# A change to a kernel

A Trainium2 kernel in raw Bass. Each change is traced through the code before it is run; then its result is given, and at the end why.

## The inputs

From the reference program:

~~~python
kernel_name = 'mk_flamingo_gated_d2_seqx_r4_02be8a'
~~~

The reference program's inputs, by name, type and shape:

~~~text
x: float32 [4, 512, 256]
ctx_1024: float32 [4, 64, 256]
g_xattn: float32 [2]
g_ffn: float32 [2]
L0_xattn_Wq: float32 [256, 256]
L0_xattn_Wk: float32 [256, 256]
L0_xattn_Wv: float32 [256, 256]
L0_xattn_Wo: float32 [256, 256]
L0_ffn_gate_w: float32 [8, 256]
L0_ffn_W1: float32 [8, 256, 1024]
L0_ffn_b1: float32 [8, 1024]
L0_ffn_W2: float32 [8, 1024, 256]
L0_ffn_b2: float32 [8, 256]
L0_ffn_sW1: float32 [256, 1024]
L0_ffn_sb1: float32 [1024]
L0_ffn_sW2: float32 [1024, 256]
L0_ffn_sb2: float32 [256]
L1_xattn_Wq: float32 [256, 256]
L1_xattn_bq: float32 [256]
L1_xattn_Wk: float32 [256, 256]
L1_xattn_bk: float32 [256]
L1_xattn_Wv: float32 [256, 256]
L1_xattn_bv: float32 [256]
L1_xattn_ln_gamma: float32 [256]
L1_xattn_ln_beta: float32 [256]
L1_ffn_Wr: float32 [256, 8]
L1_ffn_W1: float32 [8, 256, 1024]
L1_ffn_b1: float32 [8, 1024]
L1_ffn_W2: float32 [8, 1024, 256]
L1_ffn_b2: float32 [8, 256]
~~~

## The kernel

This version passes the check below. Parts that the changes do not touch are left out, as marked.

~~~python
from contextlib import ExitStack
import numpy as np
import concourse.bass as bass
from concourse import mybir
F32 = mybir.dt.float32
F16 = mybir.dt.float16
BF16 = mybir.dt.bfloat16
I32 = mybir.dt.int32
U8 = mybir.dt.uint8
ACT = mybir.ActivationFunctionType
ALU = mybir.AluOpType
AX = mybir.AxisListType.X
P = 128
B, S, D = 4, 512, 256
SC, H, DH = 64, 16, 16
E, F = 8, 1024
T = B * S
TT = T // P
TB = S // P
DC = D // P
FC = F // P
HP = H // 2
SHARED = E
ROUTED = (2 * T + E * (P - 1)) // P
W_SCALE = 64.0
ROW = 2 * D + 6
M_W2, M_DW, M_E1 = range(3)
EPS = 1e-5
SLOT = 4 * 2048
SRING = 4
RAW = 2
RAW1 = RAW + 4
def constants():
# ... lines 34 to 48 left out
    at, where = 0, {}
# ... lines 50 to 53 left out
CONST, WHERE = constants()
# ... lines 55 to 61 left out
def build(nc, a, const, out):
    with ExitStack() as ctx:
        def sb(name, shape, dt):
            return ctx.enter_context(nc.sbuf_tensor(name, shape, dt))
        def sem(name):
            return ctx.enter_context(nc.semaphore(name))
# ... lines 68 to 73 left out
        weights = sb("weights", [P, E + 1, SLOT], F16)
# ... lines 75 to 79 left out
        def cst(name):
            at, n = WHERE[name]
            return const_early[:, at:at + n] if at < EARLY else const_sb[:, at - EARLY:at - EARLY + n]
        ident = cst("ident")
# ... lines 84 to 88 left out
        gate_cols = sb("gate_cols", [P, 2, DC, E], F32)
# ... lines 90 to 127 left out
        work = sb("work", [P, 4096], F32)
        xln = work[:, 0:2048].rearrange("p (k t d) -> p k t d", k=2, t=TB)
        xlnT = work[:, 2048:4096].rearrange("p (k c s) -> p k c s", k=2, c=DC)
# ... lines 131 to 134 left out
        s_hid = work[:, 1024:2048].rearrange("p (k s) -> p k s", k=2)
        s_pair = work[:, 2048:4096].bitcast(F16).rearrange("p (k l s) -> p k l s", k=SRING, l=2)
        row_arena = sb("row_arena", [P, TT * ROW // 2], F32)
        rows_out = row_arena[:, :].bitcast(F16).rearrange("p (t r) -> p t r", t=TT)
        row_words = row_arena[:, :].bitcast(I32).rearrange("p (t r) -> p t r", t=TT)
        rows_meta = row_arena[:, :].rearrange("p (t r) -> p t r", t=TT)[:, :, D:D + 3]
        ctx_in = row_arena[:, 0:512].rearrange("p (t d) -> p t d", t=2)
        ctxT2 = row_arena[:, 1024:2048].rearrange("p (c b m) -> p c b m", c=DC, b=B)
        k_pair = row_arena[:, 2088:3112].bitcast(F16).rearrange("p (l c b m) -> p l c b m", l=2, c=DC, b=B)
        v_pair = row_arena[:, 3112:4136].bitcast(F16).rearrange("p (l b d) -> p l b d", l=2, b=B)
        x_pair = work[:, :].bitcast(F16).rearrange("p (b l c s) -> p b l c s", b=B, l=2, c=DC)
        att = weights[:, 6:8, :].rearrange("p e w -> p (e w)").bitcast(F32)
        prob_pair = att[:, 0:4096].bitcast(F16).rearrange("p (h l s) -> p h l s", h=HP, l=2)
        xln0 = work[:, 2048:4096].rearrange("p (k t d) -> p k t d", k=2, t=TB)
# ... lines 149 to 152 left out
        o_pair = [att[:, at:at + 1024].bitcast(F16).rearrange("p (l c s) -> p l c s", l=2, c=DC) for at in (7168, 5120)]
        pre = weights[:, 4:6, :].rearrange("p e w -> p (e w)").bitcast(F32)
# ... lines 155 to 163 left out
        few = weights[0:2 * E + 1 + E + DC, 3, :].bitcast(F32)[:, 0:F]
        FEW_B1, FEW_GATE, FEW_BQ = (0, E + 1), 2 * E + 1, 3 * E + 1
        few_count = [FEW_BQ + DC] + [FEW_BQ] * (DC - 1) + [FEW_GATE] * (FC - DC)
        kvm_out = att[:, 0:2048]
        kvb_out = att[:, 2048:3072]
        scratch = [weights[:, e, :].bitcast(F32) for e in (E - 1, SHARED)]
# ... lines 170 to 184 stand in the diff
        def turn_ps(s):
            return s_ps if s == 0 else tp_ps
        def normed(s):
            return xln0[:, s, :, :] if s < 2 else xln[:, s % 2, :, :]
        y_ps = bank[6:8]
        s_h_ps, s_y_ps = bank[0:2], bank[2:6]
# ... lines 191 to 197 stand in the diff
        g_ready = sem("g_ready")
        var_ready, rstd_ready = sem("var_ready"), sem("rstd_ready")
        dve_step = sem("dve_step")
        pe_setup, dve_setup, act_setup = sem("pe_setup"), sem("dve_setup"), sem("act_setup")
        kv_stored = sem("kv_stored")
        ln_done, tp_done, xlnT_ready, xlnT_used = sem("ln_done"), sem("tp_done"), sem("xlnT_ready"), sem("xlnT_used")
        x_hi, x_pair_ready = sem("x_hi"), sem("x_pair_ready")
        q_done, q_hi, q_ready = sem("q_done"), sem("q_hi"), sem("q_ready")
        score_done, prob_done, prob_hi = sem("score_done"), sem("prob_done"), sem("prob_hi")
        prob_lo = [sem(f"prob_lo{k}") for k in range(2)]
        o_done, o_hi, o_ready = sem("o_done"), sem("o_hi"), sem("o_ready")
        attended, beta_ready, beta_added = sem("attended"), sem("beta_ready"), sem("beta_added")
        proj_done, x_updated = sem("proj_done"), sem("x_updated")
# ... lines 211 to 216 stand in the diff
        rows_hi, rows_lo = sem("rows_hi"), sem("rows_lo")
        x_stored = [[sem(f"x_stored{n}_{b}") for b in range(B)] for n in range(2)]
        s_turned, s_xT_ready, s_up_done, s_gelu_done = sem("s_turned"), sem("s_xT_ready"), sem("s_up_done"), sem("s_gelu_done")
        s_hi_done, s_down_done = sem("s_hi_done"), sem("s_down_done")
        s_lo_done = sem("s_lo_done")
        s_biased, s_added = sem("s_biased"), sem("s_added")
        words_ready, hot_ready, table_done = (sem(n) for n in ("words_ready", "hot_ready", "table_done"))
        rows_stored = [sem(f"rows_stored{n}") for n in range(2)]
        b2_in = [sem(f"b2_in{n}") for n in range(2)]
        x_back = [sem(f"x_back{b}") for b in range(B)]
        out_stored = sem("out_stored")
        def per_layer(name):
            return [sem(f"{name}_{n}") for n in range(2)]
# ... lines 230 to 238 left out
        unit_count = [2 * 2 * (E + 1), 2 * 2 * E]
        def unit(n, u):
            e, m, half = u // 4, (u // 2) % 2, u % 2
            if n == 0:
                e = (SHARED, *range(E))[e]
            return e, m, half
        def split_to(n, u, low):
            e, m, half = unit(n, u)
            if m == 0:
                at = 2048 * low + 1024 * half
                return weights[:, e, at:at + 1024].rearrange("p (g d) -> p g d", d=D)
            at = 4096 + 2048 * half
            return weights[:, e, at:at + 2048].rearrange("p (f l d) -> p f l d", f=FC // 2, l=2)[:, :, low, :]
        def unit_no(n, u):
# ... lines 253 to 276 stand in the diff
            eng.wait_ge(split_lo[0], len(halves) - pools)
            if pools:
                eng.wait_ge(split_lo[1], pools)
        class BlockAddress:
            def __init__(self, name, at, count, stationary):
                self.reg = nc.tensor.alloc_register(name)
                self.start = weights_at + (2 * (count - 1) if stationary else 0)
                self.at, self.count = 2 * at, count
            def point(self, expert_at):
                nc.tensor.reg_alu(self.reg, expert_at, self.start + self.at, ALU.add)
            def block(self, count=None):
                value = bass.RuntimeValue.of_register_unchecked(
                    self.reg, min_val=self.start + self.at, max_val=self.start + self.at + 2 * SLOT * (E - 1),
                    guaranteed_mod_val=0, out_of_modulus=2)
                return weight_bytes[:, bass.ds(value - self.start, 2 * (count or self.count))].bitcast(F16)
        def tile_loop(eng, n, body):
            assert ROUTED % 2 == 1
# ... lines 294 to 305 left out
            return nc.s_assert_within(e, 0, E - 1, skip_runtime_bounds_check_because="route() clamps the experts to 0 .. E - 1")
        ATTENTION_SPLITS = 4 * 4
        def attention_splits(b, h):
# ... lines 309 to 315 stand in the diff
            return [ATTENTION_SPLITS + i for i, m in enumerate(shared_split_blocks) if first <= m < end]
        def attend0_src(w):
            return a[("L0_xattn_Wq", "L0_xattn_Wk", "L0_xattn_Wv", "L0_xattn_Wo", "L1_xattn_Wq", "L1_xattn_Wk",
                      "L1_xattn_Wv")[w]]
        x_rows = a["x"].rearrange("b s d -> (b s) d")
        def batch_of(rows, b):
            return rows[b * S:(b + 1) * S, :].rearrange("(t p) d -> p t d", p=P)
        @block.sync
        def _(sp):
# ... lines 325 to 338 left out
            sp.dma_start(gate_cols[:, 1, :, :], a["L1_ffn_Wr"].rearrange("(c p) e -> p c e", p=P)).then_inc(in_few, 16)
# ... lines 340 to 348 left out
                load_w(w, in_w1)
            def load_unit(n, u):
                if n == 0 and 4 <= u < AHEAD:
# ... lines 352 to 363 stand in the diff
                else:
                    src = a[f"L{n}_ffn_W{m + 1}"][e, :, :]
                if m == 0:
                    sp.dma_start(raw_at(n, u).rearrange("p g d -> p (g d)"), src[half * P:half * P + P, :]).then_inc(in_raw[raw_no(n, u)], 16)
                else:
                    sp.dma_start(raw_at(n, u), src[half * F // 2:(half + 1) * F // 2, :].rearrange("(f p) d -> p f d", p=P))\
                      .then_inc(in_raw[raw_no(n, u)], 16)
# ... lines 371 to 375 left out
            for u in range(AHEAD + RAW):
                load_unit(0, u)
# ... lines 378 to 382 left out
            for u in range(AHEAD + RAW, 26):
                load_unit(0, u)
            def store_rows(n):
                sp.wait_ge(words_ready, n + 1)
                sp.wait_ge(rows_lo, B * (n + 1))
                sp.dma_start(token_rows[n].rearrange("(t p) r -> p t r", p=P), row_words).then_inc(rows_stored[n], 16)
            def store_x(n, b, ready, count):
                sp.wait_ge(ready, count)
# ... lines 391 to 393 left out
                    sp.wait_ge(x_stored[n][b], 16)
                sp.dma_start(b2_rows[:, :, :], a[f"L{n}_ffn_b2"].partition_broadcast(P)).then_inc(b2_in[n], 16)
            def load_ahead():
# ... lines 397 to 402 stand in the diff
                sp.dma_start(gamma, a["L1_xattn_ln_gamma"].partition_broadcast(P)).then_inc(late_in, 16)
                sp.dma_start(beta, a["L1_xattn_ln_beta"].partition_broadcast(P)).then_inc(late_in, 16)
                sp.dma_start(ones_row, const[0:1, LATE:LATE + P]).then_inc(late_in, 16)
                for u in range(RAW1):
                    sp.wait_ge(rowT_done[0], 6 + 2 * u)
                    load_unit(1, u)
            store_rows(0)
            for u in range(26, 28):
                load_unit(0, u)
# ... lines 412 to 414 left out
            for u in range(28, unit_count[0]):
                load_unit(0, u)
            for b in range(2, B):
                store_x(0, b, s_added, TB * (b + 1))
            biases(0)
            load_ahead()
# ... lines 421 to 432 stand in the diff
            sp.wait_ge(out_stored, 16)
        @block.gpsimd
        def _(pool):
# ... lines 436 to 440 left out
            def reciprocal_roots(first, count):
                for i in range(first, first + count):
                    pool.wait_ge(var_ready, i + 1)
                    nc.gpsimd.tensor_tensor(ln_rstd[:, i % 2, :], ln_rstd[:, i % 2, :], minus_half[:, :], ALU.pow).then_inc(rstd_ready, 1)
            def rows(s):
                b = s % B
# ... lines 447 to 452 stand in the diff
            def gather(n, j, k):
                if at_least(j, 2):
                    pool.wait_ge(rowT_done[n], j - 1)
# ... lines 456 to 468 left out
            def ffn_rows(n):
                def add(j, k):
# ... lines 471 to 476 left out
                    nc.gpsimd.indirect_dma_start(
                        out=x_sum[n], out_offset=bass.IndirectOffsetOnAxis(ap=add_now[:, k:k + 1], axis=0),
                        in_=y_sb[:, k, :], in_offset=None, compute_op=ALU.add).then_inc(added[n], 16)
                def body(j, q, k, last):
# ... lines 481 to 486 left out
                    if at_least(j, 2):
                        add(j - 2, k)
                tile_loop(pool, n, body)
                for j in (ROUTED - 2, ROUTED - 1):
                    add(j, j % 2)
                pool.wait_ge(row_in[1][n], 16 * ((ROUTED + 1) // 2))
            def split(n, u):
                pool.wait_ge(scaled, sum(by_pool(n, v) for v in range(u + 1)))
                nc.gpsimd.tensor_tensor(split_to(n, u, 1), raw_at(n, u), split_to(n, u, 0), ALU.subtract).then_inc(split_lo[1], 1)
            def probs_low(n):
                pool.wait_ge(prob_hi, n + 1)
                h = n % HP
                nc.gpsimd.tensor_tensor(prob_pair[:, h, 1, :], probs[:, n % 2, :], prob_pair[:, h, 0, :], ALU.subtract).then_inc(prob_lo[1], 1)
            reciprocal_roots(0, 2)
            for b in range(B):
                reciprocal_roots(b + 2, 1)
                for h in range(1, HP, 2):
                    probs_low(HP * b + h)
                if b >= 2:
                    rows(b + 2)
            reciprocal_roots(6, 2)
            rows(6)
            rows(7)
            for m in range(B * FC):
                shared_low(m)
                if m == 26:
                    first_rows(0)
            ffn_rows(0)
# ... lines 515 to 535 stand in the diff
        def _(pe):
            expert_at = [pe.alloc_register(f"expert_at{k}") for k in range(2)]
            w1_at = [[[BlockAddress(f"w1_at{f}_{c}_{l}", 2048 * l + 1024 * c + P * f, P, True) for l in range(2)]
                      for c in range(DC)] for f in range(FC)]
            w2_at = [BlockAddress(f"w2_at{f}", 4096 + 2 * D * f, 2 * D, False) for f in range(FC)]
            pe.wait_ge(in_const, 32)
            pe.wait_ge(in_ctx, 16)
            for c in range(DC):
                for t in range(2):
                    m = nc.tensor.transpose(bank[6][:, c * D + t * P:c * D + t * P + P], ctx_in[:, t, c * P:c * P + P], ident)
            m.then_inc(pe_setup, 1)
            def weight_turned(i, w):
                for c in range(DC):
                    for o in range(DC):
                        m = nc.tensor.transpose(bank[i][:, c * D + o * P:c * D + o * P + P], w_in[:, w, o, c * P:c * P + P], ident)
# ... lines 551 to 555 left out
            def transposed(s):
                pe.wait_ge(ln_done, s + 1)
                if 2 <= s <= 4:
                    pe.wait_ge(x_pair_ready, s)
                elif s > 4:
                    pe.wait_ge(xlnT_ready, s - 4)
                for c in range(DC):
                    for t in range(TB):
                        m = nc.tensor.transpose(turn_ps(s)[c][:, t * P:t * P + P], normed(s)[:, t, c * P:c * P + P], ident)
                m.then_inc(tp_done, 1)
# ... lines 566 to 591 left out
            def project(b):
                pe.wait_ge(o_ready, DC * (b + 1))
                for t in range(TB):
                    n = TB * b + t
                    if n >= 2:
                        pe.wait_ge(x_updated, n - 1)
# ... lines 598 to 600 left out
                    m.then_inc(proj_done, 1)
# ... lines 602 to 646 left out
            def logits(n, s):
                pe.wait_ge(xlnT_ready, s - 3)
# ... lines 649 to 652 left out
                m.then_inc(xlnT_used, 1)
            def router_logits(n, between):
                pe.wait_ge(x_updated, TT * (n + 1))
                for b in range(B):
                    s = 8 * n + 4 + b
                    logits(n, s)
                    if b < B - 1:
                        transposed(s + 1)
                    between(b)
            def second_keys(step):
# ... lines 663 to 676 left out
                elif step == 2:
                    pe.wait_ge(dve_setup, 7)
                    for b in range(B):
                        for c in range(DC):
                            for e in range(DC):
                                at = c * D + e * P
                                m = nc.tensor.matmul(bank[2 + b][:, at:at + P], w_in[:, 4, e, c * P:c * P + P], kv_block[:, b, e, :], start=True, stop=True)
                    m.then_inc(pe_setup, 1)
                else:
                    pe.wait_ge(act_setup, 5)
                    for b in range(B):
                        for e in range(DC):
                            at = b % 2 * D + e * P
# ... lines 690 to 715 left out
            def shared_up(m):
# ... lines 717 to 722 left out
                for c in range(DC):
                    hi, lo = s_xT[:, c, :], s_xT[:, DC + c, :]
# ... lines 725 to 729 left out
            def shared_down(m):
                b, f = m // FC, m % FC
                pe.wait_ge(s_lo_done, m + 1)
                at = 4096 + 2 * D * f
                for t in range(TB):
                    if f == 0 and b:
                        pe.wait_ge(s_added, TB * (b - 1) + t + 1)
                    hi, lo = (s_pair[:, m % SRING, l, t * P:t * P + P] for l in range(2))
# ... lines 738 to 743 left out
                i.then_inc(s_down_done, 1)
            def shared_expert():
                pe.wait_ge(rows_lo, B)
# ... lines 747 to 766 left out
            def ffn(n):
# ... lines 768 to 776 left out
                def up(j, q, k):
                    pe.wait_ge(xT_ready[n], j + 1)
                    for half in range(2):
                        if at_least(j, 2):
                            pe.wait_ge(gelu_done[half][n], j - 1)
                        for g in range(FC // 2):
                            f = half * FC // 2 + g
                            o = h_ps[k][half][:, g * P:g * P + P]
                            for c in range(DC):
                                hi, lo = xT[:, k, c * P:c * P + P], xT[:, k, (DC + c) * P:(DC + c) * P + P]
# ... lines 787 to 790 left out
                def down(j, k, after_block):
                    if at_least(j, 2):
                        pe.wait_ge(y_read[n], j - 1)
                    for f in range(FC):
                        if f % (FC // 2) == 0:
                            pe.wait_ge(hid_ready[f // (FC // 2)][n], j + 1)
                        hi, lo = hid_hi[:, k, f * P:f * P + P], hid_lo[:, k, f * P:f * P + P]
# ... lines 798 to 809 left out
                w1_blocks = [w1_at[f][c][l] for f in range(FC) for c in range(DC) for l in range(2)]
                def body(j, q, k, last):
# ... lines 812 to 814 left out
                    def after_block(f):
# ... lines 816 to 818 left out
                        if f and before_end(j, 1):
                            for i in range(len(w1_blocks) * (f - 1) // (FC - 1), len(w1_blocks) * f // (FC - 1)):
# ... lines 821 to 823 left out
                    else:
                        for f in range(FC):
# ... lines 826 to 830 left out
                split_done(pe, n, unit_count[n] - 1)
# ... lines 832 to 839 left out
            pe.wait_ge(act_setup, 4)
            router_logits(0, second_keys)
            shared_expert()
# ... lines 843 to 865 stand in the diff
        @block.scalar
        def _(act):
            act.wait_ge(in_bias, 64)
            nc.scalar.activation(gates[:, 0:4], gates[:, 0:4], ACT.Tanh).then_inc(g_ready, 1)
            act.wait_ge(pe_setup, 2)
            for i in range(2):
                m = nc.scalar.activation(wT[:, i, :, :].rearrange("p c o -> p (c o)"), bank[1 + i][:, :], ACT.Copy)
            m.then_inc(act_setup, 1)
            for pair, i in ((wq_pair, 0), (wo_pair, 3)):
                m = nc.scalar.activation(pair[:, 0, :, :].rearrange("p c o -> p (c o)"), bank[i][:, :], ACT.Copy, scale=W_SCALE)
# ... lines 876 to 881 stand in the diff
                    nc.scalar.activation(raw_at(n, u), raw_at(n, u), ACT.Copy, scale=W_SCALE).then_inc(scaled, 1)
            def read_out(s):
                act.wait_ge(tp_done, s + 1)
                nc.scalar.activation(xlnT[:, s % 2, 0, :], tp_ps[0][:, :], ACT.Copy)
                nc.scalar.activation(xlnT[:, s % 2, 1, :], tp_ps[1][:, :], ACT.Copy).then_inc(xlnT_ready, 1)
            def rows(s):
                b = s % B
                act.wait_ge(ln_done, s + 1)
                if s >= 8:
                    act.wait_ge(x_updated, 2 * TT)
                nc.scalar.activation(rows_out[:, TB * b:TB * b + TB, 0:D], xln[:, s % 2, :, :], ACT.Copy).then_inc(rows_hi, 1)
            def turn_logits(n, b, rows_too):
                s = 8 * n + 4 + b
                if b > 1:
                    act.wait_ge(xlnT_used, 4 * n + b - 1)
                if b or n == 0:
                    read_out(s)
                if rows_too:
                    rows(s)
            def x_high(s):
                act.wait_ge(tp_done, s + 1)
                for c in range(DC):
                    nc.scalar.activation(x_pair[:, s, 0, c, :], turn_ps(s)[c][:, :], ACT.Copy).then_inc(x_hi, 1)
            def q_high(b):
                act.wait_ge(q_done, b + 1)
                for c in range(DC):
                    nc.scalar.activation(q_pair[:, 0, c, :], q_ps[c][:, :], ACT.Copy, scale=1.0 / W_SCALE).then_inc(q_hi, 1)
            def o_high(b, c):
                act.wait_ge(o_done, DC * b + c + 1)
                if b >= 2:
                    act.wait_ge(proj_done, TB * (b - 1))
                nc.scalar.activation(o_pair[b % 2][:, 0, c, :], o_ps[c][:, :], ACT.Copy).then_inc(o_hi, 1)
            def few_columns():
# ... lines 915 to 918 left out
                nc.scalar.activation(gate_cols[:, 0, :, :], few_ps[:, 0:DC, FEW_GATE:FEW_GATE + E], ACT.Copy).then_inc(act_setup, 1)
# ... lines 920 to 965 left out
            def shared_expert():
                for m in range(B * FC):
                    b, f = m // FC, m % FC
                    if f == 0:
                        for half in range(2):
                            act.wait_ge(s_turned, 2 * b + half + 1)
                            if half == 0 and b:
                                act.wait_ge(s_up_done, FC * b)
                            nc.scalar.activation(s_xT[:, :, half * 2 * P:(half + 1) * 2 * P], s_xT_ps, ACT.Copy).then_inc(s_xT_ready, 1)
# ... lines 975 to 980 left out
                    if m >= SRING:
                        act.wait_ge(s_down_done, m - SRING + 1)
                    nc.scalar.activation(s_pair[:, m % SRING, 0, :], s_hid[:, m % 2, :], ACT.Copy).then_inc(s_hi_done, 1)
                    if m == 2:
                        weights_of_experts(0)
                    for u in shared_splits(m, m + 1):
# ... lines 987 to 990 left out
                        split(0, u)
            def ffn(n):
                act.wait_ge(routed, n + 1)
                def body(j, q, k, last):
                    e = expert_of(act, j)
                    for half in range(2):
# ... lines 997 to 999 left out
                        for g in range(FC // 2):
                            f = half * FC // 2 + g
# ... lines 1002 to 1004 left out
                tile_loop(act, n, body)
            shared_expert()
            ffn(0)
# ... lines 1008 to 1021 stand in the diff
            V = nc.vector
            chain, norms = [0], [0]
            def link(ins):
# ... lines 1025 to 1030 left out
            V.tensor_copy(ident16[:, :], ident).then_inc(pad_ready, 1)
            link(V.tensor_copy(before16[:, :], cst("before")))
            dve.wait_ge(pe_setup, 1)
            ctx_ps = bank[6][:, :].rearrange("p (c s) -> p c s", c=DC)
# ... lines 1035 to 1039 left out
            def weight_pairs():
                dve.wait_ge(act_setup, 2)
                for pair, i in ((wq_pair, 0), (wo_pair, 3)):
                    m = V.scalar_tensor_tensor(pair[:, 1, :, :].rearrange("p c o -> p (c o)"), bank[i][:, :], W_SCALE,
                                               pair[:, 0, :, :].rearrange("p c o -> p (c o)"), ALU.mult, ALU.subtract)
                m.then_inc(dve_setup, 1)
            def keys():
                dve.wait_ge(pe_setup, 3)
                kT = bank[2][:, :].rearrange("p (c b s) -> p c b s", c=DC, b=B)
# ... lines 1049 to 1052 left out
                for c in range(DC):
                    for j in range(2):
                        m = V.scalar_tensor_tensor(k_pair[:, 1, c, :, SC * j:SC * j + SC], kT[:, c, :, :], cst("kmask")[:, j:j + 1],
                                                   k_pair[:, 0, c, :, SC * j:SC * j + SC], ALU.mult, ALU.subtract)
                m.then_inc(dve_setup, 1)
            def head_values():
# ... lines 1059 to 1063 left out
                V.tensor_tensor(v_pair[:, 1, :, :], v_heads[:, :, :], v_pair[:, 0, :, :], ALU.subtract).then_inc(dve_setup, 1)
            def second_keys(step):
# ... lines 1066 to 1072 left out
                elif step == 1:
                    dve.wait_ge(pe_setup, 8)
                    for b in range(B):
                        for c in range(DC):
                            at = (b // 2 * DC + c) * P
# ... lines 1078 to 1083 left out
            def split(n, u):
                dve.wait_ge(split_hi, unit_no(n, u) + 1)
                V.scalar_tensor_tensor(split_to(n, u, 1), raw_at(n, u), W_SCALE, split_to(n, u, 0), ALU.mult, ALU.subtract).then_inc(split_lo[0], 1)
            def moments(src):
                k = norms[0] % 2
                norms[0] += 1
                for t in range(TB):
                    m = V.bn_stats(ln_stats[:, t, :], src[:, t, :])
                link(m)
                for t in range(TB):
                    m = V.bn_aggr(ln_mv[:, k, t, :], ln_stats[:, t, :])
                link(m)
                V.tensor_scalar(ln_rstd[:, k, :], ln_mv[:, k, :, 1], EPS, None, ALU.add).then_inc(var_ready, 1)
                return norms[0]
            def normalise(src, dst, number):
                k = (number - 1) % 2
                dve.wait_ge(rstd_ready, number)
                for t in range(TB):
                    m = V.tensor_scalar(dst[:, t, :], src[:, t, :], ln_mv[:, k, t, 0:1], ln_rstd[:, k, t:t + 1], ALU.subtract, ALU.mult)
                return m
            def batch(b):
                return x_sb[:, TB * b:TB * b + TB, :]
            def norm_begin(s):
                if s < B:
                    dve.wait_ge(in_x[s], 16)
                return moments(batch(s % B))
            def norm_end(s, number):
                if s in (2, 3):
                    dve.wait_ge(q_done, s - 1)
                elif s >= 4:
                    dve.wait_ge(tp_done, s - 1)
                if s % 8 >= 6:
                    dve.wait_ge(rows_lo, s // 8 * B + s % 8 - 5)
                normalise(batch(s % B), normed(s), number).then_inc(ln_done, 1)
# ... lines 1118 to 1124 left out
            def add_attention0(b):
                for t in range(TB):
                    n = TB * b + t
                    dve.wait_ge(proj_done, n + 1)
                    V.scalar_tensor_tensor(x_sb[:, n, :], p_ps[n % 2][:, 0:D], gates[:, 5:6], x_sb[:, n, :], ALU.mult, ALU.add).then_inc(x_updated, 1)
                dve.wait_ge(x_updated, TB * b + TB)
# ... lines 1131 to 1135 left out
            def o_low(b, c):
                dve.wait_ge(o_hi, DC * b + c + 1)
                V.tensor_tensor(o_pair[b % 2][:, 1, c, :], o_ps[c][:, :], o_pair[b % 2][:, 0, c, :], ALU.subtract).then_inc(o_ready, 1)
            def attention0(b):
                number = norm_begin(b + 2)
                for h in range(0, HP, 2):
                    n = HP * b + h
                    dve.wait_ge(prob_hi, n + 1)
                    V.tensor_tensor(prob_pair[:, h, 1, :], probs[:, n % 2, :], prob_pair[:, h, 0, :], ALU.subtract).then_inc(prob_lo[0], 1)
# ... lines 1145 to 1166 left out
            def pick_experts(n):
                dve.wait_ge(xlnT_used, 4 * (n + 1))
                V.tensor_copy(lg[:, :, :].rearrange("p t e -> p (t e)"), p_ps[0][:, 0:TT * E]).then_inc(logits_done, 1)
# ... lines 1170 to 1179 left out
                V.tensor_tensor(picked16[:, 0:TT, :], pick[0][:, :, :], pick[1][:, :, :], ALU.add).then_inc(picked_ready, 1)
                V.tensor_tensor(top[0][:, :], top[0][:, :], top[1][:, :], ALU.subtract).then_inc(diff_ready, 1)
# ... lines 1182 to 1229 left out
            def row_words_of(n):
                dve.wait_ge(sig_ready, n + 1)
                dve.wait_ge(rows_hi, B * (n + 1))
# ... lines 1233 to 1237 left out
                V.tensor_scalar(rows_meta[:, :, M_E1], order[0][:, :], -1.0, float(E), ALU.mult, ALU.add).then_inc(words_ready, 1)
            def shared_result(b):
# ... lines 1240 to 1242 left out
                V.tensor_tensor(batch(b), batch(b), sb2_row.unsqueeze(1).broadcast_to([P, TB, D]), ALU.add).then_inc(s_biased, 1)
                dve.wait_ge(s_biased, (TB + 1) * b + 1)
                dve.wait_ge(s_down_done, FC * (b + 1))
                for t in range(TB):
                    x_tile = x_sb[:, TB * b + t, :]
                    V.scalar_tensor_tensor(x_tile, s_y_ps[t][:, 0:D], gates[:, 4:5], x_tile, ALU.mult, ALU.add).then_inc(s_biased, 1)
                for t in range(TB):
                    x_tile = x_sb[:, TB * b + t, :]
                    dve.wait_ge(s_biased, (TB + 1) * b + 2 + t)
                    V.scalar_tensor_tensor(x_tile, s_y_ps[t][:, D:2 * D], gates[:, 4:5], x_tile, ALU.mult, ALU.add).then_inc(s_added, 1)
            def ffn(n):
# ... lines 1254 to 1258 left out
                def pick_weight(j, k):
# ... lines 1260 to 1263 left out
                    V.tensor_tensor(row_weight[:, bass.ds(j, 1)], pick_w[:, k:k + 1], words[:, M_W2:M_W2 + 1], ALU.add).then_inc(weight_picked[n], 1)
                def split_hidden(j, k):
                    if at_least(j, 2):
                        dve.wait_ge(down_done[n], j - 1)
                    for half in range(2):
# ... lines 1269 to 1272 left out
                        V.tensor_tensor(hid_lo[:, k, f], hid[:, k, f], hid_hi[:, k, f], ALU.subtract).then_inc(hid_ready[half][n], 1)
                def result(j, q, k):
# ... lines 1275 to 1280 left out
                    V.scalar_tensor_tensor(y_sb[:, k, :], y_ps[k][:, 0:D], 1.0 / W_SCALE, b2_rows[:, bass.ds(e, 1), :].rearrange("p a d -> p (a d)"),
                                           ALU.mult, ALU.add).then_inc(biased[n], 1)
                    dve.wait_ge(biased[n], j + 1)
                    V.scalar_tensor_tensor(y_sb[:, k, :], y_ps[k][:, D:2 * D], 1.0 / W_SCALE, y_sb[:, k, :], ALU.mult, ALU.add).then_inc(y_read[n], 1)
# ... lines 1285 to 1301 left out
            first = norm_begin(0)
# ... lines 1303 to 1316 left out
            third = norm_begin(6)
            add_attention0(B - 1)
            last = norm_begin(7)
            norm_end(6, third)
            second_keys(0)
            norm_end(7, last)
# ... lines 1323 to 1326 left out
            for u in shared_splits(0, FC):
                split(0, u)
            shared_result(0)
            place_rows(0)
            for u in shared_splits(FC, 2 * FC):
                split(0, u)
            shared_result(1)
            row_tokens(0)
            for u in shared_splits(2 * FC, 3 * FC):
                split(0, u)
            shared_result(2)
            for u in shared_splits(3 * FC, 4 * FC):
                split(0, u)
# ... lines 1340 to 1343 left out
            V.tensor_scalar(beta, beta, gates[:, 1:2], None, ALU.mult).then_inc(beta_ready, 1)
            def sums1(b):
                u = normed(8 + b)
                dve.wait_ge(tp_done, 9 + b)
# ... lines 1348 to 1354 stand in the diff
                u = normed(8 + b)
                link(normalise(u, u, number))
                link(V.tensor_tensor(u, u, gamma.unsqueeze(1).broadcast_to([P, TB, D]), ALU.mult))
                dve.wait_ge(beta_added, b + 1)
                V.tensor_tensor(batch(b), batch(b), u, ALU.add).then_inc(x_updated, TB)
                dve.wait_ge(x_updated, TT + TB * (b + 1))
            def second_norm(b):
                dve.wait_ge(x_back[b], 16)
                layer_norm(8 + b)
            for u in range(RAW1):
# ... lines 1365 to 1383 stand in the diff
            row_tokens(1)
            ffn(1)
def kernel(**inputs):
# ... lines 1387 to 1399 left out
~~~

## The check

Each version is built for the chip and then run in the instruction-level simulator with its race detector on. The run must end, and the outputs must be finite and agree with the reference within bounds. A version can fail by a data race, a semaphore race, a deadlock, NaN or inf, wrong values, a read of memory that it has not written, or a refusal by the build. The simulator fills memory that was never written with NaN and refuses most reads of bytes that still belong to an earlier tile.

## Change 1, to the kernel above

~~~diff
--- before.py
+++ after.py
@@ -170,15 +170,20 @@
         from_tile = [w[:, 0:TT * (ROUTED + 2)].rearrange("p (t i) -> p t i", t=TT) for w in scratch]
         tile_hot = [w[:, 704:704 + TT * (ROUTED + 1)].bitcast(F16).rearrange("p (k t i) -> p k t i", k=2, t=TT) for w in scratch]
         row_hot = [w[:, 1408:1408 + TT * P].bitcast(F16).rearrange("p (k t r) -> p k t r", k=2, t=TT) for w in scratch]
-        late = row_arena[:, :]
+        late = weights[:, SHARED, :].bitcast(F32)
         kvm = late[:, 0:2048].rearrange("p (b c e) -> p b c e", b=B, c=DC)
         kvb = late[:, 2048:3072].rearrange("p (b d) -> p b d", b=B)
         gamma = late[:, 3072:3328]
         beta = late[:, 3328:3584]
         ones_row = late[0:1, 3584:3584 + P]
+        last_place = weights[:, E - 1, :].bitcast(F32)
+        router_xln = last_place[:, 0:2048].rearrange("p (k t d) -> p k t d", k=2, t=TB)
+        router_xlnT = last_place[:, 2048:4096].rearrange("p (k c s) -> p k c s", k=2, c=DC)
         bank = [ctx.enter_context(nc.psum_tensor(f"bank{i}", [P, 512], F32)) for i in range(8)]
         tp_ps, q_ps, o_ps, s_ps, p_ps = bank[0:2], bank[0:2], bank[2:4], bank[4:6], bank[6:8]
         kv_ps = bank[2:4]
+        def attended_ps(i):
+            return bank[2 + 2 * (i // TB % 2) + i % TB // 2][:, i % 2 * D:i % 2 * D + D]
         few_ps = bank[7][:, 0:FC * 32].rearrange("p (f r) -> p f r", f=FC)
         xT_ps = [bank[k][:, 0:256].bitcast(F16) for k in range(2)]
         h_ps = [bank[2:4], bank[4:6]]
@@ -191,7 +196,7 @@
         s_xT_ps = bank[6][:, :].bitcast(F16).rearrange("p (c r) -> p c r", c=2 * DC)
         in_const, in_ctx, in_w, in_w1, in_few, in_bias, in_sb2 = (sem(n) for n in ("in_const", "in_ctx", "in_w", "in_w1", "in_few", "in_bias", "in_sb2"))
         in_x = [sem(f"in_x{b}") for b in range(B)]
-        in_raw = [sem(f"in_raw{k}") for k in range(RAW + 12)]
+        in_raw = [sem(f"in_raw{k}") for k in range(RAW + 8 + 16)]
         padded = sem("padded")
         pad_ready = sem("pad_ready")
         consts_ready = sem("consts_ready")
@@ -211,6 +216,7 @@
         split_hi, scaled = sem("split_hi"), sem("scaled")
         split_lo = [sem(f"split_lo{k}") for k in range(2)]
         late_in = sem("late_in")
+        router_ln_done, router_tp_done, router_xlnT_ready = sem("router_ln_done"), sem("router_tp_done"), sem("router_xlnT_ready")
         logits_done = sem("logits_done")
         diff_ready, sig_ready = sem("diff_ready"), sem("sig_ready")
         picked_ready, count_done, routed = sem("picked_ready"), sem("count_done"), sem("routed")
@@ -253,24 +259,38 @@
             return u + (unit_count[0] if n else 0)
         AHEAD = 8
         PLACE = 12
+        LAST_SPLITS = 24
+        ROWS_AT, LATE6_AT, LATE5_AT, WORK_AT = (RAW + 4 * i for i in range(4))
+        PLACES1 = [*range(RAW), *range(ROWS_AT, ROWS_AT + 4), *range(LATE6_AT, LATE6_AT + 4), *range(LATE5_AT, LATE5_AT + 4),
+                   *range(RAW), *range(LATE6_AT, LATE6_AT + 4), *range(RAW), *range(LATE6_AT, LATE6_AT + 4),
+                   *range(WORK_AT, WORK_AT + 4), *range(RAW)]
+        assert len(PLACES1) == unit_count[1]
         def raw_no(n, u):
             if n == 0:
                 return RAW + u if u < AHEAD else u % RAW
-            k = u % RAW1
+            k = PLACES1[u]
             return k if k < RAW else AHEAD + k
         def raw_at(n, u):
             k = raw_no(n, u)
             if k < RAW:
                 return raw[:, k, :].rearrange("p (g d) -> p g d", d=D)
-            e, at = (PLACE // 4 - 1 + (k - RAW) // 4, (k - RAW) % 4) if n == 0 else (SHARED, k - RAW - AHEAD)
-            return weights[:, e, :].bitcast(F32)[:, 1024 * at:1024 * (at + 1)].rearrange("p (g d) -> p g d", d=D)
+            if n == 0:
+                at = k - RAW
+                area = weights[:, PLACE // 4 - 1 + at // 4, :].bitcast(F32)
+            else:
+                at = PLACES1[u] - RAW
+                area = (row_arena, weights[:, 6, :].bitcast(F32), weights[:, 5, :].bitcast(F32), work)[at // 4]
+            return area[:, 1024 * (at % 4):1024 * (at % 4 + 1)].rearrange("p (g d) -> p g d", d=D)
+        def last_user(u):
+            before = [v for v in range(u) if PLACES1[v] == PLACES1[u]]
+            return before[-1] if before else None
         def raw_loaded(n, u):
             if n == 0:
                 return 16 if u < AHEAD else 16 * ((u - AHEAD) // RAW + 1)
             before = (unit_count[0] - AHEAD) // RAW if raw_no(1, u) < RAW else 0
-            return 16 * (before + u // RAW1 + 1)
+            return 16 * (before + PLACES1[:u + 1].count(PLACES1[u]))
         def by_pool(n, u):
-            return n == 1 and u >= RAW1 and u % 2 == 1
+            return n == 1 and (u >= RAW1 and u % 2 == 1 or u >= LAST_SPLITS)
         def split_done(eng, n, u):
             halves = [(m, v) for m in range(n + 1) for v in range(unit_count[m]) if m < n or v <= u]
             pools = sum(by_pool(m, v) for m, v in halves)
@@ -309,7 +329,7 @@
             n = HP * b + h
             return range(ATTENTION_SPLITS * n // (B * HP), ATTENTION_SPLITS * (n + 1) // (B * HP))
         def attention1_splits(b):
-            first, count = RAW1, unit_count[1] - RAW1
+            first, count = RAW1, LAST_SPLITS - RAW1
             return range(first + count * b // B, first + count * (b + 1) // B)
         shared_split_blocks = [*range(0, 10), *range(19, 29)]
         def shared_splits(first, end):
@@ -352,12 +372,13 @@
                     sp.wait_ge(pe_setup, 4)
                 if n == 0 and u >= AHEAD + RAW:
                     split_done(sp, 0, u - RAW)
-                if n == 1 and u < RAW:
-                    split_done(sp, 0, unit_count[0] - 1)
-                elif n == 1 and u < RAW1:
-                    sp.wait_ge(s_down_done, B * FC)
-                elif n == 1:
-                    split_done(sp, 1, u - RAW1)
+                if n == 1:
+                    if u < RAW:
+                        split_done(sp, 0, unit_count[0] - 1)
+                    elif last_user(u) is not None:
+                        split_done(sp, 1, last_user(u))
+                    elif PLACES1[u] >= WORK_AT:
+                        sp.wait_ge(x_updated, 2 * TT)
                 e, m, half = unit(n, u)
                 if e == SHARED:
                     src = (a["L0_ffn_sW1"], a["L0_ffn_sW2"])[m]
@@ -397,6 +418,7 @@
                 sp.wait_ge(s_turned, 2 * B)
                 sp.wait_ge(rows_stored[0], 16)
                 sp.wait_ge(kv_stored, 32)
+                sp.wait_ge(s_down_done, B * FC)
                 sp.wait_ge(rowT_done[0], 4)
                 sp.dma_start(kvm.rearrange("p b c e -> p (b c e)"), kv_dram).then_inc(late_in, 16)
                 sp.dma_start(kvb.rearrange("p b d -> p (b d)"), kv_bias_dram).then_inc(late_in, 16)
@@ -421,12 +443,14 @@
             sp.wait_ge(added[0], 16 * ROUTED)
             for b in range(B):
                 sp.dma_start(x_sb[:, TB * b:TB * b + TB, :], batch_of(x_sum[0], b)).then_inc(x_back[b], 16)
-            for u in range(RAW1, unit_count[1]):
+            for u in range(RAW1, 26):
                 load_unit(1, u)
             for b in range(B):
                 store_x(1, b, x_updated, TT + TB * (b + 1))
+            for u in range(26, unit_count[1]):
+                load_unit(1, u)
             store_rows(1)
-            sp.wait_ge(ln_done, 16)
+            sp.wait_ge(router_ln_done, B)
             biases(1)
             sp.wait_ge(added[1], 16 * ROUTED)
             sp.dma_start(out.rearrange("b s d -> (b s) d"), x_sum[1][0:T, :]).then_inc(out_stored, 16)
@@ -447,6 +471,10 @@
                 pool.wait_ge(rows_hi, s // 8 * B + b + 1)
                 hi = rows_out[:, TB * b:TB * b + TB, 0:D]
                 nc.gpsimd.tensor_tensor(rows_out[:, TB * b:TB * b + TB, D:2 * D], xln[:, s % 2, :, :], hi, ALU.subtract).then_inc(rows_lo, 1)
+            def router_rows_low(b):
+                pool.wait_ge(rows_hi, B + b + 1)
+                hi = rows_out[:, TB * b:TB * b + TB, 0:D]
+                nc.gpsimd.tensor_tensor(rows_out[:, TB * b:TB * b + TB, D:2 * D], router_xln[:, b % 2, :, :], hi, ALU.subtract).then_inc(rows_lo, 1)
             def shared_low(m):
                 pool.wait_ge(s_hi_done, m + 1)
                 nc.gpsimd.tensor_tensor(s_pair[:, m % SRING, 1, :], s_hid[:, m % 2, :], s_pair[:, m % SRING, 0, :], ALU.subtract).then_inc(s_lo_done, 1)
@@ -515,21 +543,25 @@
             pool.wait_ge(beta_ready, 1)
             roots = 2 * B
             reciprocal_roots(roots, 2)
-            for b in range(B):
+            roots += 2
+            def add_beta(b):
                 pool.wait_ge(ln_done, 9 + b)
                 nc.gpsimd.tensor_tensor(x_sb[:, TB * b:TB * b + TB, :], x_sb[:, TB * b:TB * b + TB, :],
                                         beta.unsqueeze(1).broadcast_to([P, TB, D]), ALU.add).then_inc(beta_added, 1)
-                reciprocal_roots(roots + 2 + 2 * b if b < 2 else roots + 4 + b, 1)
+            add_beta(0)
+            add_beta(1)
+            for b in range(B):
                 for u in attention1_splits(b):
                     if by_pool(1, u):
                         split(1, u)
-                if b < 2:
-                    reciprocal_roots(roots + 3 + 2 * b, 1)
-            reciprocal_roots(4 * B, 2)
-            for s in range(12, 16):
-                rows(s)
-                if s < 14:
-                    reciprocal_roots(s + 6, 1)
+                norms = 3 if b < B - 2 else 2
+                reciprocal_roots(roots, norms)
+                roots += norms
+                if b < B - 2:
+                    add_beta(b + 2)
+                router_rows_low(b)
+            for u in range(LAST_SPLITS, unit_count[1]):
+                split(1, u)
             first_rows(1)
             ffn_rows(1)
         @block.tensor
@@ -843,23 +875,44 @@
             ffn(0)
             pe.wait_ge(late_in, 80)
             pe.wait_ge(y_read[0], ROUTED)
-            transposed(8)
-            for b in range(B):
+            def attention1(b):
                 s = 8 + b
-                if b < B - 1:
-                    transposed(s + 1)
                 pe.wait_ge(xlnT_ready, s - 3)
+                if b >= 2:
+                    pe.wait_ge(attended, TB * (b - 1))
                 for t in range(TB):
                     i = TB * b + t
-                    if i >= 2:
-                        pe.wait_ge(attended, i - 1)
-                    o = p_ps[i % 2][:, 0:D]
-                    nc.tensor.matmul(o, ones_row, kvb[0:1, b, :], start=True, stop=False)
+                    nc.tensor.matmul(attended_ps(i), ones_row, kvb[0:1, b, :], start=True, stop=False)
                     for c in range(DC):
-                        m = nc.tensor.matmul(o, xlnT[:, s % 2, c, t * P:t * P + P], kvm[:, b, c, :], start=False, stop=c == DC - 1)
+                        m = nc.tensor.matmul(attended_ps(i), xlnT[:, s % 2, c, t * P:t * P + P], kvm[:, b, c, :], start=False, stop=c == DC - 1)
                     m.then_inc(proj_done, 1)
-            transposed(12)
-            router_logits(1, lambda b: None)
+            def router1(b, after):
+                pe.wait_ge(router_ln_done, b + 1)
+                pe.wait_ge(xlnT_ready, after - 3)
+                if b:
+                    pe.wait_ge(router_xlnT_ready, b)
+                for c in range(DC):
+                    for t in range(TB):
+                        m = nc.tensor.transpose(tp_ps[c][:, t * P:t * P + P], router_xln[:, b % 2, t, c * P:c * P + P], ident)
+                m.then_inc(router_tp_done, 1)
+                pe.wait_ge(router_xlnT_ready, b + 1)
+                for t in range(TB):
+                    i = TB * b + t
+                    for c in range(DC):
+                        m = nc.tensor.matmul(p_ps[0][:, i * E:i * E + E], router_xlnT[:, b % 2, c, t * P:t * P + P], gate_cols[:, 1, c, :], start=c == 0, stop=c == DC - 1)
+                m.then_inc(xlnT_used, 1)
+            transposed(8)
+            transposed(9)
+            attention1(0)
+            attention1(1)
+            for b in range(B):
+                if b < B - 2:
+                    if b:
+                        pe.wait_ge(router_xlnT_ready, b)
+                    transposed(10 + b)
+                router1(b, min(10 + b, 8 + B - 1))
+                if b < B - 2:
+                    attention1(b + 2)
             router_counts(1)
             row_table(1)
             ffn(1)
@@ -876,6 +929,13 @@
             m.then_inc(act_setup, 1)
             def split(n, u):
                 act.wait_ge(in_raw[raw_no(n, u)], raw_loaded(n, u))
+                if n == 1 and u % 4 == 0 and u >= 4 * 5:
+                    split_done(act, 1, u - 1 if u > 4 * 5 else LATE5_AT + 3)
+                    if u == 4 * (E - 1):
+                        act.wait_ge(xlnT_used, 2 * B)
+                        act.wait_ge(rows_lo, 2 * B)
+                if n == 1 and u == 4 * 6 + 2:
+                    split_done(act, 1, u - 1)
                 nc.scalar.activation(split_to(n, u, 0), raw_at(n, u), ACT.Copy, scale=W_SCALE).then_inc(split_hi, 1)
                 if by_pool(n, u):
                     act.wait_ge(split_hi, unit_no(n, u) + 1)
@@ -1008,14 +1068,26 @@
             act.wait_ge(down_done[0], ROUTED)
             for u in range(RAW1):
                 split(1, u)
+            def router_read_out(b):
+                act.wait_ge(router_tp_done, b + 1)
+                nc.scalar.activation(router_xlnT[:, b % 2, 0, :], tp_ps[0][:, :], ACT.Copy)
+                nc.scalar.activation(router_xlnT[:, b % 2, 1, :], tp_ps[1][:, :], ACT.Copy).then_inc(router_xlnT_ready, 1)
+                if b == 0:
+                    split_done(act, 1, RAW1 - 1)
+                nc.scalar.activation(rows_out[:, TB * b:TB * b + TB, 0:D], router_xln[:, b % 2, :, :], ACT.Copy).then_inc(rows_hi, 1)
+            read_out(8)
+            read_out(9)
             for b in range(B):
-                read_out(8 + b)
                 for u in attention1_splits(b):
                     split(1, u)
-            read_out(8 + B)
-            for b in range(B):
-                turn_logits(1, b, True)
+                if b < B - 2:
+                    read_out(10 + b)
+                router_read_out(b)
+            for u in range(LAST_SPLITS, LAST_SPLITS + 2):
+                split(1, u)
             weights_of_experts(1)
+            for u in range(LAST_SPLITS + 2, unit_count[1]):
+                split(1, u)
             ffn(1)
         @block.vector
         def _(dve):
@@ -1348,7 +1420,7 @@
                 for t in range(TB):
                     i = TB * b + t
                     dve.wait_ge(proj_done, TT + i + 1)
-                    V.tensor_tensor(u[:, t, :], p_ps[i % 2][:, 0:D], u[:, t, :], ALU.add).then_inc(attended, 1)
+                    V.tensor_tensor(u[:, t, :], attended_ps(i), u[:, t, :], ALU.add).then_inc(attended, 1)
                 dve.wait_ge(attended, TB * (b + 1))
                 return moments(u)
             def add_attention1(b, number):
@@ -1365,19 +1437,25 @@
                 split(1, u)
             second_norm(0)
             second_norm(1)
+            def router_norm_end(b, number):
+                if b >= 2:
+                    dve.wait_ge(router_tp_done, b - 1)
+                    dve.wait_ge(rows_lo, B + b - 1)
+                normalise(batch(b), router_xln[:, b % 2, :, :], number).then_inc(router_ln_done, 1)
             for b in range(B):
+                splits = [u for u in attention1_splits(b) if not by_pool(1, u)]
+                for u in splits[:-1]:
+                    split(1, u)
                 number = sums1(b)
-                for u in attention1_splits(b):
-                    if not by_pool(1, u):
-                        split(1, u)
+                split(1, splits[-1])
                 add_attention1(b, number)
-                if b < 2:
-                    second_norm(b + 2)
-            numbers = [norm_begin(12), norm_begin(13)]
-            for s in range(12, 16):
-                norm_end(s, numbers[s - 12])
-                if s < 14:
-                    numbers.append(norm_begin(s + 2))
+                if b < B - 2:
+                    dve.wait_ge(x_back[b + 2], 16)
+                    later = norm_begin(10 + b)
+                number = moments(batch(b))
+                if b < B - 2:
+                    norm_end(10 + b, later)
+                router_norm_end(b, number)
             pick_experts(1)
             row_words_of(1)
             place_rows(1)
~~~

### Trace

1. The hunks, in order.
- Views: `late` moves from `row_arena` to `weights[:, SHARED]`. `router_xln` and `router_xlnT` are placed in `weights[:, 7]`. `attended_ps` uses banks 2..5.
- Semaphores: `in_raw` grows to 26, and three `router_*` semaphores are added.
- Places: `PLACES1`, `last_user`, new `raw_at` and `raw_loaded`, and `by_pool` true for every u >= 24.
- `attention1_splits` now ends at 24.
- SP: new waits per unit, `s_down_done` before the late loads, units 26..31 loaded after `store_x(1, b)`, and `router_ln_done` before `biases(1)`.
- Pool: `router_rows_low`, `add_beta`, a new root order, and the last splits.
- PE: `attention1` and `router1`, interleaved.
- ACT: waits inside `split`, and `router_read_out`.
- DVE: `sums1` reads `attended_ps(i)`, and `router_norm_end` is added.

2. Places. The lengths are 2+4+4+4+2+4+2+4+4+2 = 32, which is `unit_count[1]`. Units 2-5 use `row_arena`, 6-9 use weights 6, 10-13 weights 5, 14-15 raw, 16-19 weights 6, 20-21 raw, 22-25 weights 6, 26-29 `work`, and 30-31 raw. The highest semaphore index is 8+17 = 25, inside 26. `row_arena` has 16*518/2 = 4144 words and 4096 are used. Unit 22 is the third user of its place and `raw_loaded` gives 48. The numbers agree.

3. Do the raw loads land on live bytes? Units 2-5 follow `rows_stored[0]`. Units 6..13 are loaded after `added[0]` reaches 16*ROUTED, so layer 0's routed weights are no longer read. Unit 16 waits for split 6 and unit 25 for split 19. Units 26-29 wait for `x_updated` = 2*TT, which follows every layer 1 attention read of `xln` and, through `proj_done`, of `xlnT`. Units 30 and 31 wait for splits 20 and 21. `last_user` and the WORK branch close this.

4. Do the splits overwrite raw data? Unit 20 writes weights 5 after `split_done(act, 1, 13)`. Unit 24 writes F16 0..1023 and 2048..3071 of weights 6, where units 22 and 23 lie; it waits for split 23. Units 24 and 25 have their own raw at F16 4096..8191, which units 26 and 27 overwrite after `split_done(act, 1, 25)`. Unit 28 writes weights 7 after `xlnT_used` 8 and `rows_lo` 8. Each counter gets 4 in layer 0 and 4 in layer 1, so those values mean the last router reads are done.

5. `late` in SHARED: `sp.wait_ge(s_down_done, B * FC)` precedes the loads, so the shared matmuls no longer read it. Layer 1's routing scratch there comes after DVE has finished every `add_attention1`. `rows_out` for layer 1 shares bytes with raw 2-5, and `split_done(act, 1, RAW1 - 1)` stands before the first write. The new guard of `biases` counts the last normalise as the old one did.

6. Roots. Eight norms come from layer 0, then 9 and 10. Trip b=0 takes 11 (sums), 12 (later) and 13 (router); Pool computes exactly i = 10, 11, 12. Trip 1 takes 14..16, trips 2 and 3 two each. Norm 13 reuses slot 0 after normalise 11 was linked. No missing root.

7. Is there a cycle? PE: `transposed(8)`, `transposed(9)`, `attention1(0)`, `attention1(1)`, then `transposed(10)` needs `ln_done` 11. DVE reaches it after `sums1(0)`, whose matmuls are already issued. `router1(0, 10)` needs `xlnT_ready` 7, from `read_out(10)`. `attention1(3)` needs `attended` 8, given by `sums1(1)` before `norm_end(11)`. On ACT, unit 18 needs split 8, which DVE does in trip 0. Unit 22 needs split 16, which DVE does in trip 2 before `sums1(2)`. ACT's unit 24 needs DVE's 22 and Pool's 23, both in trip 3. `weights_of_experts(1)` waits only after units 24 and 25. No cycle appears.

8. Banks 0, 1 and 6. `router1` waits for the preceding `read_out` before reusing `tp_ps`, and `transposed(11)` waits for `router_xlnT_ready` 1. Router b=2 rewrites `router_xln[:, 0]` after `router_tp_done` 1 and `rows_lo` 5. `read_out(10)` waits for `tp_done` 11, which stands behind `attention1(0)` on PE; matmuls finish in program order. Bank 6 is written by logits only and read after `xlnT_used` 8.

9. Banks 2..5. `bank[2 + 2 * (i // TB % 2) + i % TB // 2][:, i % 2 * D:...]` gives i=0: bank 2, columns 0..255; i=1: bank 2, columns 256..511; i=2 and 3: bank 3; i=4 and 5: bank 4; i=6 and 7: bank 5. The bytes are disjoint, and `start=True` for i=1 clears bits only after tile 0's group has ended, so the values hold. Reuse by batch 2 waits for `attended` 4.

10. Is DVE's read of tile 0 kept away from PE's write of tile 1? PE does `m.then_inc(proj_done, 1)` after each tile and goes straight on to i=1 in bank 2; the wait is per batch and only for b >= 2. DVE does `dve.wait_ge(proj_done, TT + i + 1)`, 17 for i=0, and reads bank 2. Tile 1 signals 18, for which DVE has not waited. The replaced code used `p_ps[i % 2]`, so neighbours had different banks, and tile i+2 waited for `attended`.

11. Does another wait order them? Before `sums1(0)` DVE waits for split 6, which follows ACT's `read_out(9)`; that follows `transposed(9)`, which precedes `attention1(0)`. `tp_done` 9 is earlier still. Nothing covers tile 1. The same holds for tiles 2/3 of bank 3 and for later even tiles. The Trainium skill's PSUM page states that a TensorE write and a VectorE read on one bank and quadrant at once collide even at disjoint columns, and that guards must go by bank. DVE is often late through its splits, so overlap in time is possible, not certain; the missing order is certain.

12. Weighing. Places, roots, slot reuse and waits close. The one open place is the bank shared by adjacent attention tiles, with a signal after each tile. A detector working by bank order should report PE's tile 1 write against DVE's tile 0 read. One comparing bytes or actual overlap may let the version through, with right values. The forecast is a PSUM bank conflict, held with moderate confidence.

Verdict before the run: it fails with a data race (chance of passing: 50 in 100).

### Result

The version failed with a data race.

~~~text
PsumBankConflict: PSUM bank conflict (core 0): DVE READ(bank2) and the earlier PE WRITE(bank2) both use PSUM bank 2, partitions 0-31, and nothing orders them: the earlier instruction is PE instruction #3755 and engine DVE is only synchronized with PE instructions through #3752.
Prior Instruction I-2676 :  PE Matmult out=[dt.float32@bank2_set+256:[[512, 128], [1, 256]]] in=[dt.float32@weights_set+33024:[[36864, 128], [1, 256]], dt.float32@work_set+2688:[[4096, 128], [1, 128]]] start_tensor_calc=False stop_tensor_calc=True tile_size=(128, 128) tile_position=(0, 0)  update:S[proj_done]++1
Current Instruction I-5639 : DVE TensorTensor wait:S[proj_done]>=17 out=[dt.float32@work_set:[[4096, 128], [1, 256]]] in=[dt.float32@bank2_set:[[512, 128], [1, 256]], dt.float32@work_set:[[4096, 128], [1, 256]]] op=AluOpType.add  update:S[attended]++1
~~~

## Trying a fix

Step 10 found it: the message's DVE read is tile 0 in bank 2 with `proj_done` at 17, and the earlier PE write at `bank2_set+256` is tile 1, signalled by 18. DVE must wait for both tiles of a bank, in every pair of every batch.

~~~diff
--- before.py
+++ after.py
@@ -1420,5 +1420,5 @@
                 for t in range(TB):
                     i = TB * b + t
-                    dve.wait_ge(proj_done, TT + i + 1)
+                    dve.wait_ge(proj_done, TT + i // 2 * 2 + 2)
                     V.tensor_tensor(u[:, t, :], attended_ps(i), u[:, t, :], ALU.add).then_inc(attended, 1)
                 dve.wait_ge(attended, TB * (b + 1))
~~~

Tiles 0 and 1 now both wait for 18, tiles 2 and 3 for 20, so no bank is read before its last write. PE issues a whole batch without needing `attended` from that batch, so no cycle arises, and reuse by batches 2 and 3 already waits for the earlier batch. The remaining risk is a second fault among the moved places or in left-out lines that the first report hid. Chance of passing: 77 in 100.

The patched version passed the check.

The run passed, so the simulator found no further fault; the patched version was not run on a chip. The patch cures the fault and keeps the bank packing. It gives up reading an even tile while PE writes its neighbour. The cause's "in every pair of every batch" is too wide: only pairs 0/1 and 2/3 of batch 0 lacked order.

## Why change 1 failed

By the Trainium skill's PSUM page, PSUM is guarded by bank and quadrant: a TensorE write and a VectorE read there at once raise `PSUM_COLLISION`, even at disjoint columns, and the read mostly gets wrong data. A chip would be harmed whenever the two overlap in time. Before the change, `p_ps[i % 2]` put neighbours in different banks, and the per-tile `attended` wait kept PE from reusing one too early.

The trace in hindsight. The forecast was right. Step 10 decided it, in the shared bank that step 9 had mapped. Step 11 then looked for a covering wait through split 6 and `read_out(9)` and rightly found none. One sentence of step 11 is false: "and for later even tiles" holds for batch 0 only. Before `sums1(b)` for b >= 1, DVE waits in `split` for a `split_hi` that ACT gives after `router_read_out(b - 1)`. That call waits for `router_tp_done` b, which PE raises after all of `attention1(b)`. So the unordered pairs are tiles 0/1 and 2/3 of batch 0.

The result settles step 12's doubt: the checker goes by bank and by missing order, although columns differ. Step 7 rested partly on the left-out body of `weights_of_experts`. The patched version keeps the places, root order and slot reuse of steps 2 to 8, and its pass supports those closings in the simulator only.

To carry over. When a change packs two matmul outputs into one PSUM bank and quadrant, check that the reader's semaphore value covers the last TensorE write there before its first read, not just the write of the columns read, or that the later write waits for that read.
